# A change to a kernel

A Trainium2 kernel in raw Bass. Each change is traced through the code before it is run; then its result is given, and at the end why.

## The inputs

The reference program's inputs, by name, type and shape:

~~~text
x: float32 [100000, 128]
src: int32 [50000]
dst: int32 [50000]
edge_attr_48: float32 [50000, 48]
edge_weight: float32 [50000]
L0_gnn_W: float32 [512, 128]
L0_gnn_b: float32 [128]
L1_gnn_u: float32 [64, 16]
L1_gnn_W1: float32 [288, 256]
L1_gnn_b1: float32 [256]
L1_gnn_W2: float32 [256, 128]
L1_gnn_b2: float32 [128]
L2_gnn_Wq: float32 [128, 128]
L2_gnn_bq: float32 [128]
L2_gnn_Wk: float32 [128, 128]
L2_gnn_bk: float32 [128]
L2_gnn_Wv: float32 [128, 128]
L2_gnn_bv: float32 [128]
L2_gnn_Wskip: float32 [128, 128]
L2_gnn_bskip: float32 [128]
~~~

## The kernel

This version passes the check below. Parts that the changes do not touch are left out, as marked.

~~~python
from contextlib import ExitStack
import concourse.bass as bass
from concourse import mybir
F32 = mybir.dt.float32
BF16 = mybir.dt.bfloat16
I32 = mybir.dt.int32
I16 = mybir.dt.int16
ALU = mybir.AluOpType
ACT = mybir.ActivationFunctionType
AX = mybir.AxisListType
P = 128
T = 4
G = T * P
SL = 4
# ... lines 15 to 18 left out
FMAX = 3.4028234e38
# ... lines 20 to 25 left out
def gnn_kernel(nc, x_fm, x_rows, src_g, dst_g, dnext_g, src_flat, dst_flat, w_flat, attr_fm,
               W0, b0, u, W1, b1, W2, b2, Wq, bq, Wk, bk, Wv, bv, Ws, bs, out):
    N_PAD = x_rows.shape[0]
    E_PAD = -(-EDGES // (2 * G)) * 2 * G
    EG = E_PAD // G
    NI = -(-NODES // (SL * G))
    EI = -(-EG // SL)
    EC = E_PAD // P
# ... lines 34 to 37 left out
    HID = W1.shape[1]
    HC = HID // P
    UF = u.shape[1]
    N2 = -(-EI // 2)
    N0 = NI - EI - N2
    LF = P
    while E_PAD > P * LF:
        LF *= 2
    LB = LF.bit_length() - 1
    TB = LB + 7
    RP = E_PAD // LF
# ... lines 49 to 55 left out
    with ctx:
# ... lines 57 to 81 left out
        def S(name, s=""):
            key = f"{first_of(name)[0]}{s if by_slot(name) else ''}"
            if key not in sems:
                sems[key] = ctx.enter_context(nc.semaphore(key))
            return sems[key]
# ... lines 87 to 95 left out
        PAIRS = {p: dram("rows_" + "_".join(p), [2, E_PAD]) for p in (
            ("same", "samem"), ("last", "notlast"))}
        ROWS = {n: t[k:k + 1, :] for p, t in PAIRS.items() for k, n in enumerate(p)}
        ROWS["s_same"] = dram("row_s_same", [1, E_PAD])
        ROWS["inv"] = dram("row_inv", [1, E_PAD])
        PAY = dram("PAY", [E_PAD, 4], I32)
        VQ = dram("VQ", [E_PAD, 1], I32)
        SROW = dram("SROW", [1, E_PAD + 2])
        cols_d = dram("cols_d", [3, P])
        bank = [ctx.enter_context(nc.psum_tensor(f"bank{b}", [P, T, P], F32)) for b in range(8)]
        bT1, bTR, bH0, bH1, bMLP, bSK, bIN, bBK = bank
        bH = [bH0, bH1]
        ident = sb("ident", [P, P])
        W0I = sb("W0I", [P, 4, P])
# ... lines 110 to 112 left out
        W1u = sb("W1u", [UF, HID])
        ucol = sb("ucol", [UF, 1])
        b1c = sb("b1c", [P, HC])
        b1u = sb("b1u", [P, HC])
        W2s = sb("W2s", [P, HC, P])
        Wqs, Wks, Wvs = sb("Wqs", [P, P]), sb("Wks", [P, P]), sb("Wvs", [P, P])
        bqc, bkc, bvc = sb("bqc", [P, 1]), sb("bkc", [P, 1]), sb("bvc", [P, 1])
        WsI = sb("WsI", [P, P])
        heads = sb("heads", [P, P])
        drop = sb("drop", [P, P])
        lastrow = sb("lastrow", [1, P])
# ... lines 124 to 127 left out
        wmean = sb("wmean", [P, 4 + HC + 1, 8])
        ones3 = sb("ones3", [3, P], BF16)
        brow = sb("brow", [1, 3, P])
        bres = sb("bres", [1, 3, P])
        bres2 = sb("bres2", [1, 3, P])
        bsp = sb("bsp", [1, 3, 3, P], BF16)
# ... lines 134 to 152 left out
        sprev, snext = early("sprev", [P, LF]), early("snext", [P, LF])
        sold, ssame, sout, sq_f = (early(n, [P, LF]) for n in ("sold", "ssame", "sout", "sq_f"))
        dstp, dstc, dstn = early("dstp", [P, EC], I32), early("dstc", [P, EC], I32), early("dstn", [P, EC], I32)
        same, samem = early("same", [P, EC]), early("samem", [P, EC])
        notlast, last = early("notlast", [P, EC]), early("last", [P, EC])
        onesE = early("onesE", [P, EC])
        cntl, allsame, inv = early("cntl", [P, EC]), early("allsame", [P, EC]), early("inv", [P, EC])
        crow = early("crow", [1, 3, P])
        ccol = early("ccol", [P, 1])
        gdst, gdn = early("gdst", [P, EC], I32), early("gdn", [P, EC], I32)
        geq = early("geq", [P, EC])
        ctmp = early("ctmp", [P, EC])
        zrow, zrows = early("zrow", [1, P]), early("zrows", [P, P])
        payl = early("payl", [P, LF, 4], I32)
# ... lines 167 to 192 left out
        zE = slots("zE", [P, T, P])
        xT = slots("xT", [P, T, P])
        x1s, x2s, x3s = (slots(n, [P, T, P]) for n in ("x1_", "x2_", "x3_"))
        x1, x2, x3 = ([t[:, :, :] for t in x] for x in (x1s, x2s, x3s))
        x1T = slots("x1T", [P, G])
        hT = [slots(f"hT{c}_", [P, G]) for c in range(HC)]
        t2, x2T, x4 = slots("t2", [P, T, P]), slots("x2T", [P, T, P]), slots("x4", [P, T, P])
# ... lines 200 to 250 left out
        def prepared(eng):
            eng.wait_ge(S("st_rows"), 16 * 6)
            eng.wait_ge(S("st_pay"), 16)
            eng.wait_ge(S("zeroed"), 32)
            eng.wait_ge(S("tables"), 6)
# ... lines 256 to 262 stand in the diff
        assert PB0 <= N0 * SL and len(pay_blocks) - PB0 <= EI * SL
# ... lines 264 to 271 stand in the diff
            def one(i, s):
                zi = i * 2 + s // 2
                if not isinstance(i, int) or zi < EI:
# ... lines 275 to 281 left out
        def steps(eng, n, *stages, unrolled=False, peeled=0):
            def iteration(i):
                for s in range(SL):
                    for stage, lag in stages:
                        back = (s - lag) // SL
                        if not isinstance(i, int) or 0 <= i + back < n:
                            stage(i + back, (s - lag) % SL)
            most = max(lag for _, lag in stages)
            apart = 2 if most else 1
            for i in range(apart):
                iteration(i)
            if unrolled:
                for i in range(apart, n - peeled):
                    iteration(i)
            elif n - peeled > apart:
                with eng.Fori(apart, n - peeled) as i:
                    iteration(i)
            for i in range(max(apart, n - peeled), n + -(-most // SL)):
                iteration(i)
# ... lines 301 to 326 left out
        def _(sp):
# ... lines 328 to 338 left out
            sp.dma_start(dstp[:, :], dst_flat[0:E_PAD].rearrange("(p c) -> p c", p=P)).then_inc(S("ld_prep"), 16)
            sp.dma_start(dstc[:, :], dst_flat[1:E_PAD + 1].rearrange("(p c) -> p c", p=P)).then_inc(S("ld_prep"), 16)
            sp.dma_start(dstn[:, :], dst_flat[2:E_PAD + 2].rearrange("(p c) -> p c", p=P)).then_inc(S("ld_prep"), 16)
            for t, a in ((gdst, dst_g), (gdn, dnext_g)):
                sp.dma_start(t[:, :], a[:, 0:EC]).then_inc(S("ld_prep"), 16)
            for t, a in ((W0I[:, :, :], W0.rearrange("(k p) n -> p k n", p=P)),
# ... lines 345 to 353 left out
                         (brow[:, 0, :], b0.rearrange("(a p) -> a p", a=1)),
                         (brow[:, 1, :], b2.rearrange("(a p) -> a p", a=1)),
                         (brow[:, 2, :], bs.rearrange("(a p) -> a p", a=1))):
                sp.dma_start(t, a).then_inc(S("ld_const"), 16)
            sp.wait_ge(S("init_w1"), 1)
            for t, a in ((W1a[0:AF, :], W1[P:P + AF, :]),
                         (W1a[AM:AK, :], W1[P + AF:P + 2 * AF, :]),
                         (W1m[0:AF, :], W1[P + 2 * AF:P + 3 * AF, :])):
                sp.dma_start(t, a).then_inc(S("ld_const"), 16)
            sp.wait_ge(S("ends"), 1)
            for r in range(2):
                sp.dma_start(SROW[:, r * (E_PAD + 1):r * (E_PAD + 1) + 1], ends[0:1, 0:1]).then_inc(S("st_srow"), 16)
            sp.wait_ge(S("init_zero"), 1)
            for k in range(2):
# ... lines 368 to 383 stand in the diff
            sp.wait_ge(S("carry"), 32)
            sp.dma_start(crow[:, 0:2, :], cols_d[0:2, :].rearrange("(o a) p -> o a p", o=1)).then_inc(S("carry_row"), 16)
            sp.wait_ge(S("carry_scan"), 1)
            sp.dma_start(cols_d[2:3, 1:P], crow[0:1, 2, 0:P - 1]).then_inc(S("carry_out"), 16)
            sp.dma_start(cols_d[2:3, 0:1], zrow[0:1, 0:1]).then_inc(S("carry_out"), 16)
            sp.wait_ge(S("carry_out"), 32)
            sp.dma_start(ccol[:, :], cols_d[2:3, :].rearrange("a p -> p a")).then_inc(S("carry_col"), 16)
# ... lines 391 to 403 stand in the diff
                                                                           ).to_broadcast([P, 2, G])).then_inc(sem, 16)
            def row_load(t, row, g, sem, first=0, n=P):
# ... lines 406 to 408 left out
            def spmm_rows(k):
                def stage(i, s):
# ... lines 411 to 413 left out
                    row_load(fB[s], ROWS["s_same"], i * SL + s, S("ld_row", s))
# ... lines 415 to 422 left out
            def zE_store(k):
                def stage(i, s):
# ... lines 425 to 427 left out
                    sp.dma_start(rows_at(ZE[k], ZR, i * SL + s), zE[s][:, :, :]).then_inc(S("st_z2", s), 16)
# ... lines 429 to 513 left out
            sp.wait_ge(S("placed_v"), 16 * EC)
# ... lines 515 to 525 left out
            def x3_store(i, s):
# ... lines 527 to 529 left out
                sp.dma_start(rows_at(X3, 0, i * SL + s), x3[s]).then_inc(S("st_x3_", s), 16)
# ... lines 531 to 542 left out
        def _(pool):
            pool.memset(ident[:, :], 0.0).then_inc(S("ident0"), 1)
            pool.wait_ge(S("ident0"), 1)
            pool.affine_select(out=ident[:, :], in_=ident[:, :], compare_op=ALU.not_equal, fill=1.0, base=0,
                               pattern=[[-1, P]], channel_multiplier=1).then_inc(S("ident"), 1)
# ... lines 548 to 551 left out
            pool.memset(drop[:, :], 0.0).then_inc(S("drop0"), 1)
            pool.memset(lastrow[:, :], 0.0).then_inc(S("drop0"), 1)
            pool.wait_ge(S("drop0"), 2)
            pool.memset(lastrow[:, P - 1:P], 1.0)
            pool.affine_select(out=drop[:, :], in_=drop[:, :], compare_op=ALU.not_equal, fill=1.0, base=1 - P,
                               pattern=[[0, P]], channel_multiplier=1).then_inc(S("drop1"), 1)
# ... lines 558 to 576 left out
            def scatter(table, rows, index, sem):
                pool.sem_inc(S("go"), 1)
                for t in range(T):
                    pool.indirect_dma_start(
# ... lines 581 to 588 stand in the diff
                for c in pay_blocks[b]:
                    pool.indirect_dma_start(
                        out=pays[:, c, :], out_offset=None, in_=PAY,
                        in_offset=bass.IndirectOffsetOnAxis(ap=s_q[:, c:c + 1], axis=0)).then_inc(S(f"paid{b % 2}"), 16)
            def codes(first, n):
                for c in range(first, min(first + n, EC)):
                    pool.indirect_dma_start(
                        out=VQ, out_offset=bass.IndirectOffsetOnAxis(ap=s_q[:, c:c + 1], axis=0),
                        in_=s_v[:, c:c + 1], in_offset=None,
                        bounds_check=E_PAD - 1, oob_is_err=False).then_inc(S("placed_v"), 16)
            for b in range(PB0):
# ... lines 600 to 612 stand in the diff
                    pay_block(b)
                elif b < len(pay_blocks) + 2:
                    paid(pool, len(pay_blocks), b % 2)
            def z_gather(k):
                def stage(i, s):
                    if void(pool, i, s):
                        return
                    at(pool, "turned", s, seq(k, i))
                    g = i * SL + s
# ... lines 622 to 635 stand in the diff
                if void(pool, i, s):
                    return
# ... lines 638 to 643 stand in the diff
                return (EG - 1 - s) - i * SL if rev else i * SL + s
            def dst_gather(i, s):
                if void(pool, i, s):
                    return
# ... lines 648 to 654 stand in the diff
                first, end = (VR + left * k // EG for k in (g, g + 1))
                codes(first, end - first)
            steps(pool, EI, (dst_gather, 0), (v_scatter, 0), unrolled=True)
# ... lines 658 to 703 left out
        def _(pe):
            pe.wait_ge(S("ident"), 1)
            asked = 0
            def keys_turned(dst, tile, n=P):
                for j in range(LJ):
                    mm = pe.transpose(dst[:, j, 0:n], tile[0:n, j * P:(j + 1) * P], ident[0:n, 0:n])
                mm.then_inc(S("keys_turned"), 1)
            for lv in range(LB + 1, TB + 1):
                for way, dst in enumerate((bT1, bTR)):
                    asked += 1
                    pe.wait_ge(S("keys_sorted"), asked)
# ... lines 715 to 720 stand in the diff
                for k, dst in enumerate(banks):
                    for j in range(LJ):
                        b = (k * LJ + j) * P
                        mm = pe.transpose(dst[:, j, :], tile[:, b:b + P], ident[:, :])
                mm.then_inc(S("keys_turned"), 1)
            sorted_by(asked + 1)
            for a, dst in ((sq_f, bT1), (sold, bTR)):
# ... lines 728 to 731 left out
            keys_turned(bIN, sout, RP)
# ... lines 733 to 735 left out
            for k in range(8):
                mm = pe.transpose((bT1, bTR)[k // 4][0:1, k % 4, :], tot[:, k:k + 1], ident[:, :])
            mm.then_inc(S("keys_turned"), 1)
            sorted_by(asked + 6)
            for k, (row, b) in enumerate(((rowc, 0), (rowc, P), (rowm, 0), (rowm, P), (rown, 1), (rown, P + 1), (rowq, 1),
                                          (rowp, 1))):
                mm = pe.transpose(bH0[:, 0, k:k + 1], row[0:1, b:b + P], ident[0:1, 0:1])
            mm.then_inc(S("keys_turned"), 1)
# ... lines 744 to 746 left out
            pair_turned((bT1, bTR), mkey[0])
            sorted_by(asked + 9)
# ... lines 749 to 770 stand in the diff
                return mm
            def z_turn(k):
# ... lines 773 to 783 left out
            def x_turn(i, s):
# ... lines 785 to 788 left out
                turn(bBK, [xg[s][:, t, :] for t in range(T)]).then_inc(S("x_turned", s), 1)
            def z_back(k):
                def stage(i, s):
# ... lines 792 to 798 left out
                    turn(bBK, [zT[s][:, t * P:(t + 1) * P] for t in range(T)]).then_inc(S("back", s), 1)
                return stage
            def chain_a(kind, i, s):
# ... lines 802 to 811 left out
                for t in range(T):
                    mm = pe.matmul(bT1[:, t, :], xT[s][:, t, :], W0I[:, 0, :], start=False,
                                   stop=kind == "node", skip_group_check=True)
                    if kind == "s":
                        for k in range(3):
                            z = zin[k][s][:, t, :] if k < 2 else zT[s][:, t * P:(t + 1) * P]
                            mm = pe.matmul(bT1[:, t, :], z, W0I[:, k + 1, :], start=False,
                                           stop=k == 2, skip_group_check=True)
                mm.then_inc(S("mm1", s), 1)
            def bias(bank_, k):
# ... lines 822 to 838 left out
            def chain_b2(kind, i, s):
# ... lines 840 to 846 left out
                for h in range(HC):
                    cols = slice(h * P, (h + 1) * P)
                    mm = pe.matmul(bH[h][:, :, :], W1x[:, cols], x1T[s][:, :], start=True, stop=kind != "d")
                    if kind == "d":
                        pe.matmul(bH[h][:, :, :], W1a[0:AK, cols], att[s][0:AK, :], start=False, stop=False)
                        mm = pe.matmul(bH[h][:, :, :], W1m[0:AF, cols], mnt[s][0:AF, :], start=False, stop=True)
                mm.then_inc(S("hidden", s), 1)
            def chain_c(kind, i, s):
# ... lines 855 to 859 left out
                for t in range(T):
                    for h in range(HC):
                        mm = pe.matmul(bMLP[:, t, :], hT[h][s][:, t * P:(t + 1) * P], W2s[:, h, :], start=False,
                                       stop=h == HC - 1, skip_group_check=True)
                mm.then_inc(S("mlp", s), 1)
# ... lines 865 to 893 left out
            def skip(lhs, dst, sem, ones_row=True):
# ... lines 895 to 897 left out
                for t in range(T):
                    mm = pe.matmul(dst[:, t, :], lhs[0:n, t, :], WsI[0:n, :], start=ones_row, stop=True,
                                   skip_group_check=True)
                mm.then_inc(sem, 1)
# ... lines 902 to 931 left out
            for j in range(LJ):
                mm = pe.transpose(bSK[:, j, 0:RP], flat(x4[1])[0:RP, j * P:(j + 1) * P], ident[0:RP, 0:RP])
            mm.then_inc(S("v_turned"), 1)
            pe.wait_ge(S("d_v"), 1)
            all_slots(pe, "x1T", NI + 2 * EI)
            def att_q(i, s):
# ... lines 938 to 941 left out
                pe.matmul(bT1[:, :, :], Wqs[:, :], x2d[s][:, :], start=True, stop=True).then_inc(S("q_mm", s), 1)
# ... lines 943 to 964 left out
            def att_back(i, s):
# ... lines 966 to 970 left out
                for t in range(T):
                    mm = pe.matmul(bH1[:, 0, 2 * t:2 * t + 2], den[s][:, t * P:(t + 1) * P], hsel[:, :],
                                   start=True, stop=True, skip_group_check=True)
                mm.then_inc(S("agg_turned", s), 1)
            steps(pe, EI, (z_turn(4), 0), (att_q, 0), (att_alpha, 1), (att_v, 2), (att_base, 3), (att_k, 0),
# ... lines 976 to 978 left out
            steps(pe, EI, (z_turn(5), 0), (z_back(2), 1), peeled=1)
        @block.scalar
# ... lines 981 to 987 stand in the diff
            act.wait_ge(S("u_part"), 2)
            act.copy(seed_a[:, :], bT1[:, 0, :])
            act.copy(seed_c[:, :], bMLP[:, 0, :]).then_inc(S("b1u"), 1)
            act.wait_ge(S("b1u"), 2)
            def seed(kind, name, bank_, row, freed, first=0):
                def stage(i, s):
# ... lines 994 to 997 left out
                    act.copy(bank_[:, :, :], row[:, :].rearrange("p (o f) -> p o f", o=1).to_broadcast([P, T, P])
                             ).then_inc(S(name, s), 1)
                return stage
            def seed_mm1(kind, first=0):
                return seed(kind, "seeded_a", bT1, seed_a, "ln1_out", first)
            def seed_mlp(kind, first=0):
                return seed(kind, "seeded_c", bMLP, seed_c, "t2", first)
            def evac(dst, src, sem):
                act.copy(dst, src).then_inc(sem, 1)
# ... lines 1007 to 1016 left out
            def std(kind, k, first=0):
                def stage(i, s):
# ... lines 1019 to 1023 left out
                    last = kind == "node" and k == 2
                    eps = eps4c if last else eps25c if kind == "fin" else epsc
                    act.activation(sd[s][:, :], vr[s][:, :], ACT.Sqrt, bias=eps[:, :], scale=(VAR4 if last else 1.0) / P).then_inc(S(f"deviation{k}", s), 1)
# ... lines 1027 to 1114 left out
            def att_q(i, s):
# ... lines 1116 to 1119 left out
                act.activation(qT[s][:, :], flat(bT1), ACT.Identity, bias=bqc[:, :]).then_inc(S("q_out", s), 1)
# ... lines 1121 to 1145 left out
        def _(dve):
# ... lines 1147 to 1162 left out
            dve.memset(ctmp[:, :], 0.0).then_inc(S("consts"), 1)
# ... lines 1164 to 1219 left out
            for lv in range(1, LB + 1):
                for h in [1 << b for b in range(lv - 1, -1, -1)]:
                    order_step(key[at_key][:, :], h, 2 * h == 1 << lv)
# ... lines 1223 to 1228 stand in the diff
                dve.tensor_scalar(key[0][:, :], key[at_key][:, :], sigs[:, bit:bit + 1], None, ALU.mult
# ... lines 1230 to 1235 stand in the diff
                src = t_bank
                for n, h in enumerate(strides):
                    a = order_step(src, h)
                    if n < len(strides) - 1:
                        dve.drain()
# ... lines 1241 to 1246 stand in the diff
                src = a_bank
                for h in strides:
                    order_step(src, h)
                    dve.drain()
                    src = key[at_key][:, :]
            bit = LIST + 1
# ... lines 1253 to 1258 stand in the diff
            dve.drain()
            def flag_step(src, h):
                g0, g1 = halves(hflag[:, :], h)
                m, d = (t[:, :].rearrange("p (x l) -> p x l", l=h) for t in (swapm, hdiff))
                order_step(src, h, mark=m)
                dve.tensor_tensor(d, g1, g0, ALU.subtract)
# ... lines 1265 to 1268 left out
                return dve.tensor_tensor(g1, g1, d, ALU.subtract)
            src, at_key = t_bank, (LIST + 1) % 2
            for b in range(LIST, -1, -1):
                a = flag_step(src, 1 << b)
                if b:
                    dve.drain()
# ... lines 1275 to 1280 stand in the diff
            dve.drain()
            for b in range(LB - 1, -1, -1):
                flag_step(src, 1 << b)
# ... lines 1284 to 1301 left out
            dve.tensor_scalar(sold[:, :], srcn[:, :], HALF - 0.5, None, ALU.add).then_inc(S("keys_sorted"), 1)
# ... lines 1303 to 1320 left out
            def unmerge_step(n, t, h):
# ... lines 1322 to 1328 left out
                return dve.tensor_tensor(hi, hi, d, ALU.subtract)
            def pair_copy(dst, banks):
                for k, b in enumerate(banks):
# ... lines 1332 to 1336 left out
            dve.tensor_tensor(notlq[:, :], dstA[:, :], dstnA[:, :], ALU.is_equal)
# ... lines 1338 to 1340 left out
            dve.tensor_scalar(mkey[0][:, LF:2 * LF], sold[:, :], 2.0, 1.0, ALU.mult, ALU.add)
            dve.drain()
            merge_step(0, LF).then_inc(S("keys_sorted"), 1)
            dve.scalar_tensor_tensor(out=lq[:, :], in0=notlq[:, :], scalar=float(1 << 20), in1=pos[:, :],
# ... lines 1345 to 1350 stand in the diff
            turned(rounds + 3)
            pair_copy(mkey[0], (bH0, bH1))
            at_m = 0
# ... lines 1354 to 1356 left out
            dve.wait_ge(S("ld_srow"), 32)
            dve.wait_ge(S("scan_consts"), 1)
            dve.tensor_tensor(ssame[0:RP, :], sold[0:RP, :], sprev[0:RP, :], ALU.is_equal).then_inc(S("s_rows"), 1)
            dve.tensor_tensor(srcn[:, :], sold[:, :], snext[:, :], ALU.is_equal)
            dve.drain()
            dve.scalar_tensor_tensor(out=sout[0:RP, :], in0=srcn[0:RP, :], scalar=float(BIG), in1=sold[0:RP, :],
# ... lines 1363 to 1368 stand in the diff
            for n in range(LB):
                merge_step(8 + n, 1 << LB - 1 - n)
                dve.drain()
# ... lines 1372 to 1383 left out
            dve.tensor_tensor(key_d[:, :], merged[:, :], key_d[:, :], ALU.subtract)
# ... lines 1385 to 1394 left out
            for best, flags in ((qlast, lq), (plast, lp)):
                dve.tensor_tensor_scan(best[:, ::-1], low2[:, 0:LF][:, ::-1], flags[:, ::-1], TOP, ALU.max, ALU.min)
# ... lines 1397 to 1403 left out
            dve.tensor_copy(tot[:, 7:8], plast[:, 0:1]).then_inc(S("keys_sorted"), 1)
            dve.memset(rowc[:, 0:1], 0.0)
            dve.memset(rowm[:, 0:1], -8.0)
# ... lines 1407 to 1412 stand in the diff
            dve.drain()
            n = 2 * P
            dve.tensor_tensor_scan(rowc[:, 1:n + 1], ones2[0:1, 0:n], totr[:, 0:n], 0.0, ALU.mult, ALU.add)
# ... lines 1416 to 1420 left out
            dve.tensor_tensor_scan(rowp[:, 0:P][:, ::-1], low2[0:1, 0:P], totr[:, 3 * n + P:4 * n][:, ::-1], TOP,
                                   ALU.max, ALU.min).then_inc(S("keys_sorted"), 1)
            turned(rounds + 7)
            dve.tensor_copy(car[:, :], bH0[:, 0, 0:8])
            dve.drain()
            for k in range(2):
                w = slice(k * LF, (k + 1) * LF)
# ... lines 1428 to 1450 left out
            a.then_inc(S("keys_sorted"), 1)
# ... lines 1452 to 1457 left out
            a.then_inc(S("keys_sorted"), 1)
# ... lines 1459 to 1475 left out
            dve.tensor_copy(payl[:, :, 0], dstA[:, :]).then_inc(S("payload"), 1)
            dve.drain()
            dve.tensor_tensor(zcode[:, :], lq[:, :], zcode[:, :], ALU.subtract)
            dve.drain()
            dve.tensor_copy(payl[:, :, 1].bitcast(F32), wA[:, :]).then_inc(S("payload"), 1)
            dve.tensor_tensor(payl[:, :, 2], zcode[:, :], y0, ALU.add).then_inc(S("payload"), 1)
            dve.tensor_copy(payl[:, :, 3], qlast[:, :]).then_inc(S("payload"), 1)
            dve.drain()
            dve.tensor_tensor(x1i[:, :], x1i[:, :], dA[:, :], ALU.add)
            dve.tensor_tensor(vA[:, :], vA[:, :], plast[:, :], ALU.add).then_inc(S("keys_sorted"), 1)
            dve.tensor_copy(table(s_out), turned_rows(bIN)).then_inc(S("tables"), 1)
# ... lines 1487 to 1560 stand in the diff
                def stage(i, s):
                    c = li(kind, k, i + first)
# ... lines 1563 to 1709 left out
            def att_max(i, s):
# ... lines 1711 to 1723 left out
                dve.tensor_tensor(elt[s], flat(bSK), mbuf[s][:, 1:G + 1], ALU.subtract).then_inc(S("centred", s), 1)
                ready(dve, "decayed", s, i)
                dve.tensor_tensor(dlt[s], dlt[s], mbuf[s][:, 1:G + 1], ALU.subtract).then_inc(S("delta", s), 1)
# ... lines 1727 to 1743 left out
            def att_out(i, s):
# ... lines 1745 to 1759 left out
                dve.tensor_tensor(t2[s][:, :, :], bBK[:, :, :], aggn[s][:, :, :], ALU.add).then_inc(S("t3", s), 1)
# ... lines 1761 to 1785 left out
            dve.tensor_copy(flat(x4[1])[0:RP, 0:LF], flat(x4[0])[0:RP, 0:LF].bitcast(I32)).then_inc(S("v_f"), 1)
            dve.wait_ge(S("v_turned"), 1)
            dve.tensor_copy(d_v[:, :].rearrange("p (a j) -> p j a", j=LJ), bSK[:, 0:LJ, 0:RP]).then_inc(S("d_v"), 1)
# ... lines 1789 to 1820 left out
def kernel(**inputs):
# ... lines 1822 to 1828 left out
    E_PAD = -(-E // (SL * G)) * SL * G
    if N_PAD != 2 * E_PAD:
        N_PAD = max(N_PAD, 2 * E_PAD)
        E_PAD = N_PAD // 2
# ... lines 1833 to 1866 left out
~~~

## The check

Each version is built for the chip and then run in the instruction-level simulator with its race detector on. The run must end, and the outputs must be finite and agree with the reference within bounds. A version can fail by a data race, a semaphore race, a deadlock, NaN or inf, wrong values, a read of memory that it has not written, or a refusal by the build. The simulator fills memory that was never written with NaN and refuses most reads of bytes that still belong to an earlier tile.

## Change 1, to the kernel above

~~~diff
--- before.py
+++ after.py
@@ -256,7 +256,7 @@
         PIECES, RUN = 28, 8
         assert N_X % (RUN * PIECES) == 0
         PAY0, PAY1 = 5, 2
-        V0, V1, V2 = 3, 0, 0
+        VG1, VG2, VG3 = 40, 36, 44
         pay_blocks = [range(c, min(c + PAY0, EC)) for c in range(0, min(EC, N0 * SL * PAY0), PAY0)]
         PB0 = len(pay_blocks)
         pay_blocks += [range(c, min(c + PAY1, EC)) for c in range(N0 * SL * PAY0, EC, PAY1)]
@@ -264,8 +264,6 @@
         for g in range(EG):
             landed = PB0 * PAY0 + PAY1 * (g - 1) if g < len(pay_blocks) - PB0 + 2 else EC
             assert T * g + T <= max(landed, PB0 * PAY0)
-        VA = (PB0 - 1) * V0
-        VB = min(len(pay_blocks) - PB0, EI * SL) * V1 + max(EI * SL - (len(pay_blocks) - PB0), 0) * V2
         def paid(eng, n, parity):
             eng.wait_ge(S(f"paid{parity}"), 16 * sum(len(b) for b in pay_blocks[parity:n:2]))
         def half(stage, e):
@@ -368,16 +366,6 @@
                 sp.dma_start(ZE[k][0:ZR, :].rearrange("(p r) f -> p r f", p=P),
                              zrows[:, :].rearrange("p (o f) -> p o f", o=1).to_broadcast([P, ZR // P, P])
                              ).then_inc(S("zeroed"), 16)
-            sp.wait_ge(S("keys_sorted"), 2 * (TB - LB) + 1)
-            sp.dma_start(SROW[:, 1:E_PAD + 1].rearrange("a (p f) -> (a p) f", f=LF), sold[0:RP, :]
-                         ).then_inc(S("st_srow"), 16)
-            sp.wait_ge(S("st_srow"), 48)
-            for t, o in ((sprev, 0), (snext, 2)):
-                sp.dma_start(t[0:RP, :], SROW[:, o:o + E_PAD].rearrange("a (p f) -> (a p) f", f=LF)
-                             ).then_inc(S("ld_srow"), 16)
-            sp.wait_ge(S("payload"), 4)
-            sp.dma_start(PAY.rearrange("(p f) w -> p (f w)", f=LF),
-                         payl[0:RP, :, :].rearrange("p f w -> p (f w)")).then_inc(S("st_pay"), 16)
             sp.wait_ge(S("cnt_local"), 2)
             sp.dma_start(cols_d[0:1, :].rearrange("a p -> p a"), cntl[:, EC - 1:EC]).then_inc(S("carry"), 16)
             sp.dma_start(cols_d[1:2, :].rearrange("a p -> p a"), allsame[:, EC - 1:EC]).then_inc(S("carry"), 16)
@@ -391,13 +379,23 @@
             sp.wait_ge(S("flags"), 1)
             for nm, t in (("same", same), ("samem", samem), ("notlast", notlast), ("last", last)):
                 sp.dma_start(ROWS[nm].rearrange("a (p c) -> (a p) c", p=P), t[:, :]).then_inc(S("st_rows"), 16)
-            sp.wait_ge(S("inv"), 1)
+            sp.wait_ge(S("keys_sorted"), 2 * (TB - LB) + 1)
+            sp.dma_start(SROW[:, 1:E_PAD + 1].rearrange("a (p f) -> (a p) f", f=LF), sold[0:RP, :]
+                         ).then_inc(S("st_srow"), 16)
+            sp.wait_ge(S("st_srow"), 48)
+            for t, o in ((sprev, 0), (snext, 2)):
+                sp.dma_start(t[0:RP, :], SROW[:, o:o + E_PAD].rearrange("a (p f) -> (a p) f", f=LF)
+                             ).then_inc(S("ld_srow"), 16)
+            sp.wait_ge(S("s_rows"), 1)
+            sp.dma_start(ROWS["s_same"].rearrange("a (p f) -> (a p) f", f=LF), ssame[0:RP, :]).then_inc(S("st_rows"), 16)
+            sp.wait_ge(S("inv"), 2)
             sp.dma_start(ROWS["inv"].rearrange("a (p c) -> (a p) c", p=P), inv[:, :]).then_inc(S("st_rows"), 16)
             sp.wait_ge(S("bias_split"), 3)
             for k in range(3):
                 sp.dma_start(bias3[k:k + 1, :, :], bsp[0:1, k, :, :]).then_inc(S("ld_bias"), 16)
-            sp.wait_ge(S("s_rows"), 1)
-            sp.dma_start(ROWS["s_same"].rearrange("a (p f) -> (a p) f", f=LF), ssame[0:RP, :]).then_inc(S("st_rows"), 16)
+            sp.wait_ge(S("payload"), 4)
+            sp.dma_start(PAY.rearrange("(p f) w -> p (f w)", f=LF),
+                         payl[0:RP, :, :].rearrange("p f w -> p (f w)")).then_inc(S("st_pay"), 16)
             prepared(sp)
             def pair_load(t, pair, g, sem):
                 sp.dma_start(t[:, :, :], PAIRS[pair][:, epos(g)].rearrange("(o k) n -> o k n", o=1
@@ -581,8 +579,9 @@
                         out=table, out_offset=bass.IndirectOffsetOnAxis(ap=index[t], axis=0),
                         in_=rows[t], in_offset=None,
                         bounds_check=table.shape[0] - 1, oob_is_err=False).then_inc(sem, 16)
-            pool.wait_ge(S("tables"), 1)
-            pool.wait_ge(S("st_pay"), 16)
+            prepared(pool)
+            for s in range(SL):
+                pool.memset(x2T[s][:, :, :], 1.0).then_inc(S("ones_rows"), 1)
             def pay_block(b):
                 if b >= 2:
                     paid(pool, b - 1, b % 2)
@@ -600,13 +599,8 @@
                 if b >= 2:
                     ready(pool, "mm1", (b - 2) % SL, (b - 2) // SL)
                 pay_block(b)
-                if b == 1:
-                    pool.wait_ge(S("tables"), 5)
-                if b >= 1:
-                    codes((b - 1) * V0, V0)
             for parity in range(2):
                 paid(pool, PB0, parity)
-            prepared(pool)
             def pay_more(i, s):
                 b = PB0 + i * SL + s
                 if b < len(pay_blocks):
@@ -622,14 +616,13 @@
                     index = pay_cols(2 if k else 0, g)
                     gather([x_rows, ZE[0], ZE[1]][k], P, gat[s], index, S("gathered", s))
                 return stage
-            def codes_more(i, s):
-                g = i * SL + s
-                codes(VA + sum(V1 if b < len(pay_blocks) - PB0 else V2 for b in range(g)),
-                      V1 if g < len(pay_blocks) - PB0 else V2)
-            steps(pool, EI, (pay_more, 0), (z_gather(0), 0), (codes_more, 0), unrolled=True)
+            steps(pool, EI, (pay_more, 0), (z_gather(0), 0), unrolled=True)
+            pool.wait_ge(S("tables"), 5)
+            codes(0, VG1)
             all_slots(pool, "st_z2", EI * 16)
             pool.wait_ge(S("zeroed"), 32)
             steps(pool, N2, (two(z_gather(1)), 0), unrolled=True)
+            codes(VG1, VG2)
             all_slots(pool, "st_z2", 2 * EI * 16)
             all_slots(pool, "st_x4", 16 * NI)
             def x_gather(i, s):
@@ -638,6 +631,7 @@
                 reuse(pool, "x_turned", s, i)
                 gather(x_rows, P, xg[s], cols(s_src, i * SL + s), S("gathered_x", s))
             steps(pool, EI, (z_gather(2), 0), (x_gather, 0), unrolled=True)
+            codes(VG1 + VG2, VG3)
             all_slots(pool, "st_x1_", (NI + EI) * 16)
             all_slots(pool, "turned", 3 * EI)
             def edge_group(i, s, rev):
@@ -648,7 +642,7 @@
                 at(pool, "x1_turned", s, ci("d", i))
                 at(pool, "t2", s, ci("d", i))
                 gather(X1, P, gat[s], cols(d_x1, edge_group(i, s, True)), S("gathered", s))
-            VR = VA + VB
+            VR = VG1 + VG2 + VG3
             def v_scatter(i, s):
                 g = i * SL + s
                 left = max(EC - VR, 0)
@@ -715,6 +709,17 @@
                     keys_turned(dst, key[0])
                     if lv == TB and way:
                         keys_turned(bH0, hflag)
+                    if lv == TB - 1 and way:
+                        pe.wait_ge(S("W_ready"), 8)
+                        pe.wait_ge(S("b_rows"), 3)
+                        pe.matmul(bBK[:, 0, :], drop[:, :], WsI[:, :], start=True, stop=False, skip_group_check=True)
+                        pe.matmul(bBK[:, 0, :], lastrow[:, :], brow[:, 2, :], start=False, stop=True,
+                                  skip_group_check=True).then_inc(S("Ws_mm"), 1)
+                        pe.wait_ge(S("ld_const"), 16 * 19)
+                        for c in range(HC):
+                            mm = pe.matmul(bBK[:, 1, c:c + 1], W1u[:, c * P:(c + 1) * P], ucol[:, :],
+                                           start=True, stop=True, skip_group_check=True)
+                        mm.then_inc(S("u_part"), 1)
             def sorted_by(n):
                 pe.wait_ge(S("keys_sorted"), n)
             def pair_turned(banks, tile):
@@ -749,22 +754,15 @@
             keys_turned(bH0, x1i, RP)
             keys_turned(bH1, vA, RP)
             pe.wait_ge(S("tables"), 6)
-            pe.wait_ge(S("W_ready"), 6 + HC)
-            pe.matmul(bBK[:, 0, :], drop[:, :], WsI[:, :], start=True, stop=False, skip_group_check=True)
-            pe.matmul(bBK[:, 0, :], lastrow[:, :], brow[:, 2, :], start=False, stop=True, skip_group_check=True
-                      ).then_inc(S("Ws_mm"), 1)
-            pe.wait_ge(S("ld_const"), 16 * 19)
-            for c in range(HC):
-                mm = pe.matmul(bT1[:, c, 0:1], W1u[:, c * P:(c + 1) * P], ucol[:, :], start=True, stop=True)
-            mm.then_inc(S("u_part"), 1)
             pe.wait_ge(S("b1u"), 1)
-            pe.wait_ge(S("W_ready"), 7 + HC)
+            pe.wait_ge(S("W_ready"), 9)
             pe.wait_ge(S("ld_bias"), 48)
             pe.wait_ge(S("consts"), 1)
             for k, dst in enumerate((bT1, bMLP)):
                 mm = pe.matmul(dst[:, :, :], ones3[:, :], bias3[:, k:k + 1, :].to_broadcast([3, T, P]),
                                start=True, stop=True, skip_group_check=True)
             mm.then_inc(S("u_part"), 1)
+            pe.wait_ge(S("ones_rows"), SL)
             def turn(dst, tiles):
                 for t in range(T):
                     mm = pe.transpose(dst[:, t, :], tiles[t], ident[:, :])
@@ -981,7 +979,7 @@
         def _(act):
             act.wait_ge(S("u_part"), 1)
             for c in range(HC):
-                a = act.activation(b1u[:, c:c + 1], bT1[:, c, 0:1], ACT.Identity, bias=b1c[:, c:c + 1])
+                a = act.activation(b1u[:, c:c + 1], bBK[:, 1, c:c + 1], ACT.Identity, bias=b1c[:, c:c + 1])
             a.then_inc(S("b1u"), 1)
             act.wait_ge(S("b1u"), 1)
             act.wait_ge(S("consts"), 1)
@@ -1223,6 +1221,74 @@
                     dve.drain()
             def turned(n):
                 dve.wait_ge(S("keys_turned"), n)
+            centred_w = [W0I[:, k, :] for k in range(4)] + [W2s[:, c, :] for c in range(HC)] + [WsI[:, :]]
+            wide = [slice(0, EC // 2), slice(EC // 2, EC)]
+            def flags_beside(n):
+                if n == 1:
+                    dve.wait_ge(S("ld_prep"), 80)
+                    dve.tensor_tensor(same[:, :], dstc[:, :], dstp[:, :], ALU.is_equal).then_inc(S("prep"), 1)
+                    dve.tensor_tensor(notlast[:, :], dstc[:, :], dstn[:, :], ALU.is_equal)
+                elif n == 2:
+                    dve.tensor_tensor(last[:, :], dstc[:, :], dstn[:, :], ALU.not_equal)
+                    dve.wait_ge(S("prep"), 1)
+                    dve.tensor_scalar(samem[:, :], same[:, :], 0.5, FMAX, ALU.subtract, ALU.mult
+                                      ).then_inc(S("prep"), 1)
+                elif n == 3:
+                    dve.tensor_tensor_scan(cntl[:, :], same[:, :], onesE[:, :], 0.0, ALU.mult, ALU.add
+                                           ).then_inc(S("cnt_local"), 1)
+                elif n == 4:
+                    dve.tensor_tensor_scan(allsame[:, :], same[:, :], ctmp[:, :], 1.0, ALU.mult, ALU.add
+                                           ).then_inc(S("cnt_local"), 1)
+                elif n == 5:
+                    dve.wait_ge(S("prep"), 2)
+                    dve.tensor_scalar(samem[:, :], samem[:, :], 2.0, None, ALU.mult).then_inc(S("flags"), 1)
+                    dve.tensor_tensor(geq[:, :], gdst[:, :], gdn[:, :], ALU.is_equal)
+                elif n == 6:
+                    dve.wait_ge(S("ld_const"), 16 * 19)
+                    dve.wait_ge(S("ident"), 1)
+                    dve.wait_ge(S("drop1"), 1)
+                    dve.tensor_tensor(W0I[:, 0, :], W0I[:, 0, :], ident[:, :], ALU.add)
+                    dve.tensor_tensor(WsI[:, :], WsI[:, :], ident[:, :], ALU.add)
+                    dve.tensor_tensor(drop[:, :], ident[:, :], drop[:, :], ALU.subtract).then_inc(S("W_ready"), 1)
+                elif n == 7:
+                    for k, w in enumerate(centred_w):
+                        dve.bn_stats(wmean[:, k, 0:6], w)
+                elif n == 8:
+                    for k in range(len(centred_w)):
+                        dve.bn_aggr(wmean[:, k, 6:8], wmean[:, k, 0:6])
+                elif n == 9:
+                    for k, w in enumerate(centred_w):
+                        dve.tensor_scalar(w, w, wmean[:, k, 6:7], None, ALU.subtract).then_inc(S("W_ready"), 1)
+                elif n == 10:
+                    for k in range(3):
+                        dve.bn_stats(wmean[0:1, k, 0:6], brow[:, k, :])
+                    dve.wait_ge(S("carry_row"), 16)
+                    dve.tensor_tensor_scan(crow[:, 2, :], crow[:, 1, :], crow[:, 0, :], 0.0, ALU.mult, ALU.add
+                                           ).then_inc(S("carry_scan"), 1)
+                elif n == 11:
+                    for k in range(3):
+                        dve.bn_aggr(wmean[0:1, k, 6:8], wmean[0:1, k, 0:6])
+                elif n == 12:
+                    for k in range(3):
+                        dve.tensor_scalar(brow[:, k, :], brow[:, k, :], wmean[0:1, k, 6:7], None, ALU.subtract
+                                          ).then_inc(S("b_rows"), 1)
+            def bias_split(n):
+                if n == 1:
+                    dve.tensor_copy(bsp[:, 0, :, :], brow[:, :, :]).then_inc(S("bias_split"), 1)
+                elif n == 2:
+                    dve.wait_ge(S("bias_split"), 1)
+                    dve.tensor_tensor(bres[:, :, :], brow[:, :, :], bsp[:, 0, :, :], ALU.subtract
+                                      ).then_inc(S("prep"), 1)
+                elif n == 3:
+                    dve.wait_ge(S("prep"), 3)
+                    dve.tensor_copy(bsp[:, 1, :, :], bres[:, :, :]).then_inc(S("bias_split"), 1)
+                elif n == 4:
+                    dve.wait_ge(S("bias_split"), 2)
+                    dve.tensor_tensor(bres2[:, :, :], bres[:, :, :], bsp[:, 1, :, :], ALU.subtract
+                                      ).then_inc(S("prep"), 1)
+                elif n == 5:
+                    dve.wait_ge(S("prep"), 4)
+                    dve.tensor_copy(bsp[:, 2, :, :], bres2[:, :, :]).then_inc(S("bias_split"), 1)
             rounds = 0
             for lv in range(LB + 1, TB):
                 bit = lv - LB
@@ -1230,6 +1296,7 @@
                                   ).then_inc(S("keys_sorted"), 1)
                 at_key = 0
                 rounds += 1
+                flags_beside(rounds)
                 turned(rounds)
                 strides = [1 << b for b in range(bit - 1, -1, -1)]
                 at_key = len(strides) % 2
@@ -1241,6 +1308,7 @@
                     src = key[at_key][:, :]
                 a.then_inc(S("keys_sorted"), 1)
                 rounds += 1
+                flags_beside(rounds)
                 turned(rounds)
                 strides = [1 << b for b in range(LB - 1, -1, -1)]
                 at_key = 0
@@ -1253,6 +1321,10 @@
             dve.tensor_scalar(key[0][:, :], key[at_key][:, :], sigs[:, bit:bit + 1], None, ALU.mult
                               ).then_inc(S("keys_sorted"), 1)
             rounds += 1
+            dve.wait_ge(S("b_rows"), 3)
+            bias_split(1)
+            dve.wait_ge(S("Ws_mm"), 1)
+            dve.tensor_copy(WsI[:, :], bBK[:, 0, :]).then_inc(S("W_ready"), 1)
             turned(rounds)
             dve.tensor_copy(hflag[:, :].rearrange("p (j a) -> p j a", a=P),
                             sides[:, :].rearrange("p (o a) -> p o a", o=1).to_broadcast([P, LJ, P]))
@@ -1275,6 +1347,10 @@
                 src = key[at_key][:, :]
             a.then_inc(S("keys_sorted"), 1)
             rounds += 2
+            bias_split(2)
+            dve.wait_ge(S("carry_col"), 16)
+            dve.scalar_tensor_tensor(out=ctmp[:, :], in0=allsame[:, :], scalar=ccol[:, 0:1], in1=cntl[:, :],
+                                     op0=ALU.mult, op1=ALU.add).then_inc(S("counted"), 1)
             turned(rounds)
             src, at_key = a_bank, 0
             dve.tensor_copy(hflag[:, :], h_bank)
@@ -1345,6 +1421,7 @@
                                      op0=ALU.mult, op1=ALU.add)
             dve.tensor_scalar(npos[:, 0:LF], pos[:, :], 1.0 - NS, None, ALU.add)
             dve.tensor_scalar(npos[:, LF:2 * LF], pos[:, :], 1.0, None, ALU.add)
+            bias_split(3)
             turned(rounds + 2)
             dve.tensor_copy(table(s_q), turned_rows(bT1)).then_inc(S("tables"), 1)
             dve.tensor_copy(table(s_src), turned_rows(bTR)).then_inc(S("tables"), 1)
@@ -1363,6 +1440,9 @@
                                      op0=ALU.mult, op1=ALU.add).then_inc(S("keys_sorted"), 1)
             dve.scalar_tensor_tensor(out=lp[:, :], in0=srcn[:, :], scalar=float(1 << 20), in1=pos[:, :],
                                      op0=ALU.mult, op1=ALU.add).then_inc(S("keys_sorted"), 1)
+            dve.wait_ge(S("counted"), 1)
+            dve.reciprocal(inv[:, wide[0]], ctmp[:, wide[0]]).then_inc(S("inv"), 1)
+            bias_split(4)
             turned(rounds + 5)
             at_m = 1 - LB % 2
             pair_copy(mkey[at_m], (bMLP, bSK))
@@ -1407,6 +1487,8 @@
             dve.memset(rown[:, 2 * P:2 * P + 1], TOP)
             dve.memset(rowq[:, P:P + 1], TOP)
             dve.memset(rowp[:, P:P + 1], TOP)
+            dve.reciprocal(inv[:, wide[1]], ctmp[:, wide[1]]).then_inc(S("inv"), 1)
+            bias_split(5)
             turned(rounds + 6)
             for k, b in enumerate((bT1, bTR)):
                 dve.tensor_copy(totr[:, k * T * P:(k + 1) * T * P], flat(b)[0:1, :])
@@ -1487,74 +1569,9 @@
             turned(rounds + 11)
             dve.tensor_copy(table(d_x1), turned_rows(bH0)).then_inc(S("tables"), 1)
             dve.tensor_copy(table(s_v), turned_rows(bH1)).then_inc(S("tables"), 1)
-            dve.wait_ge(S("ld_prep"), 80)
-            dve.tensor_tensor(same[:, :], dstc[:, :], dstp[:, :], ALU.is_equal).then_inc(S("prep"), 1)
-            dve.tensor_tensor(notlast[:, :], dstc[:, :], dstn[:, :], ALU.is_equal)
-            dve.tensor_tensor(last[:, :], dstc[:, :], dstn[:, :], ALU.not_equal)
-            dve.tensor_tensor(geq[:, :], gdst[:, :], gdn[:, :], ALU.is_equal)
-            dve.drain()
-            dve.tensor_scalar(samem[:, :], same[:, :], 0.5, FMAX, ALU.subtract, ALU.mult).then_inc(S("prep"), 1)
-            dve.wait_ge(S("prep"), 2)
-            dve.tensor_scalar(samem[:, :], samem[:, :], 2.0, None, ALU.mult).then_inc(S("flags"), 1)
             dve.scalar_tensor_tensor(out=d_out[:, :], in0=geq[:, :], scalar=float(BIG), in1=d_x1[:, :],
                                      op0=ALU.mult, op1=ALU.add).then_inc(S("tables"), 1)
-            dve.tensor_tensor_scan(cntl[:, :], same[:, :], onesE[:, :], 0.0, ALU.mult, ALU.add
-                                   ).then_inc(S("cnt_local"), 1)
-            dve.drain()
-            dve.memset(ctmp[:, :], 0.0)
-            dve.drain()
-            dve.tensor_tensor_scan(allsame[:, :], same[:, :], ctmp[:, :], 1.0, ALU.mult, ALU.add
-                                   ).then_inc(S("cnt_local"), 1)
-            dve.wait_ge(S("carry_row"), 16)
-            dve.tensor_tensor_scan(crow[:, 2, :], crow[:, 1, :], crow[:, 0, :], 0.0, ALU.mult, ALU.add
-                                   ).then_inc(S("carry_scan"), 1)
-            dve.wait_ge(S("carry_col"), 16)
-            dve.scalar_tensor_tensor(out=ctmp[:, :], in0=allsame[:, :], scalar=ccol[:, 0:1], in1=cntl[:, :],
-                                     op0=ALU.mult, op1=ALU.add).then_inc(S("prep"), 1)
-            dve.wait_ge(S("prep"), 3)
-            dve.reciprocal(inv[:, :], ctmp[:, :]).then_inc(S("inv"), 1)
-            dve.wait_ge(S("ld_const"), 16 * 19)
-            dve.wait_ge(S("ident"), 1)
-            dve.tensor_tensor(W0I[:, 0, :], W0I[:, 0, :], ident[:, :], ALU.add)
-            dve.tensor_tensor(WsI[:, :], WsI[:, :], ident[:, :], ALU.add)
-            dve.drain()
-            centred_w = [W0I[:, k, :] for k in range(4)] + [W2s[:, c, :] for c in range(HC)] + [WsI[:, :]]
-            for k, w in enumerate(centred_w):
-                dve.bn_stats(wmean[:, k, 0:6], w)
-            dve.drain()
-            for k in range(len(centred_w)):
-                dve.bn_aggr(wmean[:, k, 6:8], wmean[:, k, 0:6])
-            dve.drain()
-            for k, w in enumerate(centred_w):
-                dve.tensor_scalar(w, w, wmean[:, k, 6:7], None, ALU.subtract).then_inc(S("W_ready"), 1)
-            for k in range(3):
-                dve.bn_stats(wmean[0:1, k, 0:6], brow[:, k, :])
-            dve.drain()
-            for k in range(3):
-                dve.bn_aggr(wmean[0:1, k, 6:8], wmean[0:1, k, 0:6])
-            dve.drain()
-            for k in range(3):
-                dve.tensor_scalar(brow[:, k, :], brow[:, k, :], wmean[0:1, k, 6:7], None, ALU.subtract)
-            dve.drain()
-            dve.wait_ge(S("drop1"), 1)
-            dve.tensor_tensor(drop[:, :], ident[:, :], drop[:, :], ALU.subtract).then_inc(S("W_ready"), 1)
-            dve.wait_ge(S("Ws_mm"), 1)
-            dve.tensor_copy(WsI[:, :], bBK[:, 0, :]).then_inc(S("W_ready"), 1)
-            left = brow
-            for k in range(3):
-                dve.tensor_copy(bsp[:, k, :, :], left[:, :, :]).then_inc(S("bias_split"), 1)
-                if k < 2:
-                    dve.wait_ge(S("bias_split"), k + 1)
-                    nxt = [bres, bres2][k]
-                    dve.tensor_tensor(nxt[:, :, :], left[:, :, :], bsp[:, k, :, :], ALU.subtract
-                                      ).then_inc(S("prep"), 1)
-                    dve.wait_ge(S("prep"), k + 4)
-                    left = nxt
             prepared(dve)
-            for s in range(SL):
-                dve.memset(zE[s][:, :, :], 0.0)
-                dve.memset(x2T[s][:, :, :], 1.0)
-                dve.memset(x3[s], 0.0)
             dve.memset(zT[SL - 1][:, :], 0.0).then_inc(S("carry0"), 1)
             dve.wait_ge(S("carry0"), 1)
             def power(kind, k, first=0):
~~~

### Trace

1. Hunks in order.
 - Constants V0, V1, V2 become VG1, VG2, VG3 = 40, 36, 44. VA and VB go.
 - sp: the SROW, sprev/snext and PAY transfers move later and the `s_same` store moves ahead of `inv`; `inv` is waited at 2.
 - pool: `prepared(pool)` comes first, then four x2T memsets with `ones_rows`; `codes` runs in three blocks.
 - pe: the Ws product and u product move into the key rounds, into bBK[:,0,:] and bBK[:,1,c]. Waits W_ready 8, `b_rows` 3 and later W_ready 9 and `ones_rows` 4.
 - act: b1u reads bBK[:,1,c].
 - dve: flags, counts, weight centring and bias split move into `flags_beside(1..12)` and `bias_split(1..5)`. The zE, x2T and x3 memsets and the second ctmp memset go.

2. Does `flags_beside` reach every n? TB = LB + 7, so `range(LB + 1, TB)` has 6 levels with two calls each: n = 1..12. Every branch runs once.

3. W_ready. `bH = [bH0, bH1]` is indexed by h in range(HC), and the base waits of 6+HC and 7+HC become 8 and 9, which fits HC = 2. centred_w has 4+2+1 = 7 entries. n=6 gives 1, n=9 gives 7, total 8; the WsI copy gives 9. All come from DVE in order, so each threshold names one increment.

4. Can the PE block deadlock? At lv = TB-1, way 1, `asked` is 12. PE transposes, increments keys_turned to 12, and only then waits W_ready 8 and b_rows 3. DVE increments keys_sorted to 12, runs n=12 (b_rows 3), then waits turned(12). DVE next raises keys_sorted to 13 and waits Ws_mm, which PE gives before it waits keys_sorted 13. No cycle.

5. SP order. `cnt_local` 2 comes from n=3 and n=4. Then `carry`, `carry_row` 16 (waited at n=10), `carry_scan` (n=10), and `carry_col` 16, which DVE awaits at rounds = 14, before keys_sorted 15. SP waits keys_sorted 2*7+1 = 15 only after `carry_col` and `flags`. `s_rows` then precedes both `inv` increments on DVE, and `bias_split` 3 comes before turned(rounds+6). `payload` 4 is later still. None of those DVE instructions needs a later SP transfer. n=6 waits ld_const 304, issued before SP's `cnt_local` wait; the producers of init_w1 and ends are left out.

6. Same-engine dependences on DVE. The Trainium skill warns that the DVE's pipeline flush does not make a same-engine read-after-write safe. Between n=1 and n=2 the first half at bit 1 has one stride, and its printed loop adds no drain. Is `same` read too early? `dve.wait_ge(S("prep"), 1)` in n=2 closes it. n=2 to 3 and every even-to-odd pair have at least LB drains; n=7 to 8 has at least three; n=11 to 12 has at least five. samem's in-place doubling waits prep 2. bres waits bias_split 1, and the next steps wait prep 3, bias_split 2 and prep 4, matching increments 3 and 4. ctmp to reciprocal waits `counted`.

7. Who zeros ctmp for n=4? `dve.memset(ctmp[:, :], 0.0).then_inc(S("consts"), 1)` stands before the sort, with the sort's drains between. The only other write is the `counted` one, after allsame has been scanned. Closed. For onesE at n=3 the writer is left out, and `scan_consts` is waited only later, so this order cannot be settled from the print.

8. drop, lastrow, brow for the Ws product. n=6 waits ident and drop1, then writes drop and increments W_ready. n=12 centres brow and increments b_rows. WsI is centred last at n=9. PE waits for both totals. The copy into WsI waits Ws_mm. All ordered.

9. bBK: 4*128*4 = 2048 bytes, one bank. PE ends the Ws product with Ws_mm, then writes bBK[:,1,0] and bBK[:,1,1]. DVE waits only Ws_mm before reading bBK[:,0,:]; ACT waits only u_part 1 before reading bBK[:,1,:]. The bytes are disjoint, and the second start=True clears bits, not data. The Trainium skill says two engines in one bank and quadrant collide when they access it at the same time, two readers included. Can they coincide? DVE gets turned(12) before PE starts the Ws product. It must then run the LB strides (LB at least 7, each over the key tile with a drain), a tensor_scalar and bias_split(1). PE meanwhile has two products of 128 columns and two of one column, and ACT two reads of one column; ld_const is already met, since n=6 waited it. They fall well apart in time, but no semaphore orders them: a possible conflict, met only if bank conflicts are judged by order alone.

10. bBK afterwards: PE next writes it in `turn`, after b1u and W_ready 9, so those visible rewrites are ordered. Uses inside left-out transposes cannot be checked.

11. x2T on pool. `prepared(pool)` needs st_rows 96, st_pay, zeroed 32 and tables 6, which covers the early buffers' stores and DVE's last table. Could a later writer of x2T overtake the memset? PE waits `ones_rows` = SL before its first `turn`, and evacuations of turned banks follow PE. Four increments of 1 reach SL = 4. SBUF writes from GpSimd are legal.

12. Pool waits: `ready(pool, "mm1", ...)` starts at b=2. PE needs only ones_rows, which pool gives before `pay_block(0)`. No cycle.

13. Codes: blocks [0,40), [40,76), [76,120), each clipped by `min(first + n, EC)`. VR = 120 and v_scatter spreads EC - 120 over EG, ending at EC. If EC is under 120, `left` is 0. placed_v totals 16*EC, as SP waits. tables 5 is already implied.

14. inv halves: [0, EC//2) and [EC//2, EC), one increment each; SP waits 2 before storing. The whole row is written.

15. Removed zE and x3 memsets. Both tiles are stored whole. z_back turns all 128 columns of each t, so a full evacuation of zE is natural. Their writers are left out and no printed line shows a partial one. x2T, whose ones row needs a fill, kept its fill.

16. Weighing: counts, waits and drains agree. The riskiest access is DVE's read of bBK[:,0,:] beside PE's and ACT's use of bBK[:,1,c]. It is disjoint in bytes and separated by the LB sort strides, though not by a semaphore. Next come onesE and the dropped memsets, both resting on left-out lines. No certain fault appears; the forecast is a pass, with a bank conflict as the main alternative.

Verdict before the run: it passes the check (chance of passing: 62 in 100).

### Result

The version failed with a data race.

~~~text
PsumBankConflict: PSUM bank conflict (core 0): DVE READ(bank7) and the earlier PE WRITE(bank7) both use PSUM bank 7, partitions 0-31, and nothing orders them: the earlier instruction is PE instruction #52 and engine DVE is only synchronized with PE instructions through #50.
Prior Instruction I-17958 :  PE Matmult out=[dt.float32@bank7_set+129:[[512, 128], [1, 1]]] in=[dt.float32@ucol_set:[[1, 16], [1, 1]], dt.float32@W1u_set+128:[[256, 16], [1, 128]]] start_tensor_calc=True stop_tensor_calc=True tile_size=(32, 128) tile_position=(0, 0)  update:S[u_part]++1
Current Instruction I-26744 : DVE TensorCopy wait:S[Ws_mm]>=1 out=[dt.float32@WsI_set:[[128, 128], [1, 128]]] in=[dt.float32@bank7_set:[[512, 128], [1, 128]]]  update:S[W_ready]++1
~~~

## Trying a fix

Step 9 found this: the matmul updating `u_part` is the PE WRITE to bank7+129, and DVE's TensorCopy into `WsI` waits only `Ws_mm`, PE #50, not #52. DVE must also wait `u_part` 1 and, for ACT's bank reads, `b1u` 1.

~~~diff
--- before.py
+++ after.py
@@ -1325,4 +1325,6 @@
             bias_split(1)
             dve.wait_ge(S("Ws_mm"), 1)
+            dve.wait_ge(S("u_part"), 1)
+            dve.wait_ge(S("b1u"), 1)
             dve.tensor_copy(WsI[:, :], bBK[:, 0, :]).then_inc(S("W_ready"), 1)
             turned(rounds)
~~~

Both PE products and ACT's reads now precede DVE's read. PE and ACT reach their first increments without the WsI copy, so no cycle forms. The second increments of `u_part` and `b1u` follow W_ready 9, hence these waits, so the counts are safe. What remains is a fault the stop hid: the dropped zE and x3 memsets, or a left-out use of a moved buffer. A pass is somewhat more likely than not. Chance of passing: 70 in 100.

The patched version failed with a data race.

~~~text
RaceCondition: Single-core race (core 0)
READ(d_x1) without proper synchronization with prior op WRITE(d_x1) which is DVE instruction #704, but this READ is only synchronized with DVE instructions through #702.
Prior Instruction I-27258 : DVE TensorCopy wait:S[keys_turned]>=26 out=[dt.int32@d_x1_set:[[392, 128], [1, 4], [4, 98]]] in=[dt.float32@bank2_set:[[512, 128], [128, 4], [1, 98]]]  update:S[tables]++1
Current Instruction I-27260 : DVE TensorScalarPtr out=[dt.int32@d_out_set:[[392, 128], [1, 392]]] in=[dt.float32@geq_set:[[392, 128], [1, 392]], 8388608, dt.int32@d_x1_set:[[392, 128], [1, 392]]] op0=AluOpType.mult reverse0=False op1=AluOpType.add reverse1=False apply_transpose=False is_tensor_scalar_addr=False is_scalar_tensor_tensor=True is_tensor_tensor_scan=False negate_second_output=False  update:S[tables]++1
~~~

### A second try, on top of the first

The first fault is gone: the run passes the `WsI` copy, I-26744, and stops at I-27260, on another fault that it hid. DVE #704, I-27258, copies bank2 into `d_x1`. I-27260 reads `d_x1` for `d_out`, and DVE is synchronized only through #702. Between them stands just the `s_v` copy. Before the change, the flag work with its `dve.drain()` and `prep` waits stood there; the change moved it into `flags_beside` and left `d_out` directly behind. Trace step 6 checked the moved chains but missed this one. The read needs the write's completion: a drain between the `s_v` copy and `d_out` supplies it and changes no count. `geq`, the other input, was written at n=5, with sort drains since.

~~~diff
--- before.py
+++ after.py
@@ -1572,4 +1572,5 @@
             dve.tensor_copy(table(d_x1), turned_rows(bH0)).then_inc(S("tables"), 1)
             dve.tensor_copy(table(s_v), turned_rows(bH1)).then_inc(S("tables"), 1)
+            dve.drain()
             dve.scalar_tensor_tensor(out=d_out[:, :], in0=geq[:, :], scalar=float(BIG), in1=d_x1[:, :],
                                      op0=ALU.mult, op1=ALU.add).then_inc(S("tables"), 1)
~~~

The drain completes both table copies before `d_out` reads `d_x1`, as the old flag work did. It waits for DVE alone, so no cycle or semaphore count can change. The moved DVE steps before this point ran without a report. What remains untested lies later: the x2T fill on Pool, the code blocks, and the dropped zE and x3 memsets, whose partners are left out. A pass is likely. Chance of passing: 75 in 100.

The patched version passed the check.

The run confirms the patched version under the check; it was not run on a chip. The two edits cure their faults. `b1u` 1 already implies `u_part` 1, so DVE "must also wait `u_part` 1" is false: that wait adds nothing. Given up is DVE's freedom to copy `WsI` while PE and ACT finish the u work. No run tested either wait, or the removed zE and x3 memsets, alone.

## Why change 1 failed

Two engines' accesses to one PSUM bank and quadrant need an order even where their bytes are disjoint: the Trainium skill's PSUM page says to guard by bank and quadrant, not by address. Before the change the u products went to `bT1`, so `Ws_mm` was enough.

The second rule is that a DVE read of what an earlier DVE instruction wrote needs a drain or a wait that covers that write. The moved flag work had supplied a `dve.drain()` in front of `d_out`.

On a chip, harm to the `WsI` copy needs simultaneous access. The DVE sort strides make that unlikely, yet nothing rules it out; not run.

The trace in hindsight. Step 9 found the exact pair: "no semaphore orders them: a possible conflict, met only if bank conflicts are judged by order alone." It then leaned on estimated timing. The check runs a race detector and counts a failure by data race, so missing order decides, and that was enough to forecast a failure. Step 16 ranked this certain gap in ordering below a pass. Step 5 also miscounts: DVE awaits `carry_col` after `rounds += 2`, when `rounds` is 15 and `keys_sorted` is 14; its conclusion, that this wait comes before `keys_sorted` 15, still holds.

Step 16's "waits and drains agree" is false. No step visited the shortened distance between the `d_x1` copy and `d_out`, which the second run reported as a race; the patched version adds a `dve.drain()` there. In trn2 measurements of such reads, one intervening DVE op removed the stale data, and the `s_v` copy is one, so harm on a chip is doubtful; this was not run.

To carry over. When a change packs a second matmul result into a PSUM bank, check that each access by another engine to that bank and quadrant is ordered before or after every PE write there, not just the write of its own columns; readers on two engines need an order between them too. Judge it by semaphores, not by estimated time. When a change moves work away, check whether its drains and waits also ordered the lines that stay behind.
